# A change to a kernel

A Trainium2 kernel in Tile for eight cores. Each change is traced through the code before it is run; then its result is given, and at the end why.

## The inputs

From the reference program:

~~~python
kernel_name = 'mk_macaron_d1_jaxref_r8_9f22a4'
_drawn_inputs = setup_float32
def setup_float32(seed: int=0):
    np.random.seed(seed)
    _w = jnp.asarray
    def _L0_attn_setup():
        import jax, jax.numpy as jnp
        import numpy as np
        N_HEAD = 32
        ROPE_BASE = 10000.0
        def _rope_cos_sin(T, n_elem, dtype):
            theta = 1.0 / ROPE_BASE ** (jnp.arange(0, n_elem, 2, dtype=dtype) / n_elem)
            seq_idx = jnp.arange(T, dtype=dtype)
            idx_theta = jnp.outer(seq_idx, theta)
            idx_theta2 = jnp.concatenate([idx_theta, idx_theta], axis=-1)
            return (jnp.cos(idx_theta2), jnp.sin(idx_theta2))
        def _apply_rope(x, cos, sin):
            d2 = x.shape[-1] // 2
            rot = jnp.concatenate([-x[..., d2:], x[..., :d2]], axis=-1)
            return x * cos + rot * sin
        key = jax.random.key(0)
        k1, k2, k3, k4 = jax.random.split(key, 4)
        B, T, C = (1, 256, 512)
        s_in = 1.0 / np.sqrt(C)
        return {'x': jax.random.normal(k1, (B, T, C), jnp.float32), 'w_attn': jax.random.normal(k2, (3 * C, C), jnp.float32) * s_in, 'w_proj': jax.random.normal(k3, (C, C), jnp.float32) * s_in, 'adapter_wte': jax.random.normal(k4, (10, C), jnp.float32), 'gating': jnp.ones((1,), jnp.float32)}
    _L0_attn_in = _L0_attn_setup()
    def _L0_ffn_setup():
        import jax, jax.numpy as jnp
        import numpy as np
        HIDDEN = 512
        INTER = 1376
        def _ternary_quantize(w):
            scale = jnp.mean(jnp.abs(w))
            return jnp.clip(jnp.round(w / scale), -1.0, 1.0) * scale
        key = jax.random.key(0)
        kx, kg, ku, kd = jax.random.split(key, 4)
        x = jax.random.normal(kx, (2, 256, HIDDEN), dtype=jnp.float32)
        w_gate = _ternary_quantize(jax.random.normal(kg, (INTER, HIDDEN), dtype=jnp.float32) * 0.02)
        w_up = _ternary_quantize(jax.random.normal(ku, (INTER, HIDDEN), dtype=jnp.float32) * 0.02)
        w_down = _ternary_quantize(jax.random.normal(kd, (HIDDEN, INTER), dtype=jnp.float32) * 0.02)
        return {'x': x, 'w_gate': w_gate, 'w_up': w_up, 'w_down': w_down}
    _L0_ffn_in = _L0_ffn_setup()
    _d = {'L0_attn_x': _L0_attn_in['x'], 'L0_attn_w_attn': _L0_attn_in['w_attn'], 'L0_attn_w_proj': _L0_attn_in['w_proj'], 'L0_attn_adapter_wte': _L0_attn_in['adapter_wte'], 'L0_attn_gating': _L0_attn_in['gating'], 'L0_ffn_w_gate': _L0_ffn_in['w_gate'], 'L0_ffn_w_up': _L0_ffn_in['w_up'], 'L0_ffn_w_down': _L0_ffn_in['w_down']}
    _x0 = _d['L0_attn_x']
    _d['L0_attn_x'] = jax.random.normal(jax.random.fold_in(jax.random.key(0), 1), (4, 512, 512), dtype=_x0.dtype)
    del _x0
    return _d
def setup_float32(seed=0):
    import zlib
    import numpy as np
    out = dict(_drawn_inputs(seed))
    spreads = {}
    factors = {}
    for name, (base, spread) in spreads.items():
        noise = np.random.default_rng([zlib.crc32(name.encode()), seed]).standard_normal(out[name].shape)
        drawn = base * np.exp(spread * noise) if base else spread * noise
        out[name] = jnp.asarray(drawn.astype(out[name].dtype))
    for name, factor in factors.items():
        out[name] = (out[name] * factor).astype(out[name].dtype)
    return out
def setup_inputs():
    return {k: jnp.asarray(v).astype(jnp.bfloat16) for k, v in setup_float32(0).items()}
~~~

## The kernel

This version passes the check below.

~~~python
import numpy as np
import ml_dtypes
import concourse.bass as bass
import concourse.tile as tile
from concourse import mybir
from concourse.libnrt import (
    PhysicalAddress,
    get_dma_mask_from_physical,
    logical_to_physical_core_id,
)
BF = mybir.dt.bfloat16
F32 = mybir.dt.float32
I8 = mybir.dt.int8
ALU = mybir.AluOpType
AF = mybir.ActivationFunctionType
AX = mybir.AxisListType
LIMIT = 16.0 * 64.0**2
HF = 0.5 - 2.0**-17
I_TILES = [i * 128 for i in range(8)] + [992, 1120, 1248]
def input_shard_spec():
    return {"L0_attn_x": (("core_a", "core_b"), None, None)}
def _consts():
    ident = np.eye(128)
    r = np.arange(128)
    rot = r[:, None] == (r[None, :] ^ 8)
    mav = (r[:, None] // 16) == (r[None, :] // 16)
    tri = r[None, :] >= r[:, None]
    sel = np.zeros((128, 128))
    for a in range(10):
        sel[a, a::16] = 1
    par = np.stack([(r // 16) % 2 == 0, (r // 16) % 2 == 1], 1)
    ones = np.zeros((128, 2, 32))
    ones[:, 0, 0:16] = 1
    ones[:, 1, 16:32] = 1
    theta = 1.0 / 10000.0 ** (np.arange(0, 16, 2, dtype=np.float32) / np.float32(16))
    ang = np.outer(np.arange(512, dtype=np.float32), theta.astype(np.float32)).astype(np.float32)
    ang = np.concatenate([ang, ang], -1)
    cos, sin = np.cos(ang).T, np.sin(ang).T
    sgn = np.where(np.arange(16) < 8, -1.0, 1.0)[:, None]
    low = np.where(r[None, :] <= r[:, None], 3e38, -3e38)
    blk = r[:, None] // 16 == np.arange(32)[None, :]
    parts = [
        ident, rot, np.tile(cos, (8, 1)), np.tile(sin * sgn, (8, 1)), mav, tri, sel, par, ones.reshape(128, 64), low, blk
    ]
    names = ["ident", "rot", "cos", "sin", "mav", "tri", "sel", "par", "ones", "low", "blk"]
    offs, o = {}, 0
    for n, p in zip(names, parts):
        offs[n] = (o, o + p.shape[1])
        o += p.shape[1]
    return np.concatenate([p.astype(np.float32) for p in parts], 1).astype(ml_dtypes.bfloat16), offs
def kernel(tc, ins, outs):
    nc = tc.nc
    x, w_attn, w_proj = ins["L0_attn_x"], ins["L0_attn_w_attn"], ins["L0_attn_w_proj"]
    adapter, gating = ins["L0_attn_adapter_wte"], ins["L0_attn_gating"]
    w_gate, w_up, w_down = ins["L0_ffn_w_gate"], ins["L0_ffn_w_up"], ins["L0_ffn_w_down"]
    out = outs[0]
    cdata, coff = _consts()
    cdram = nc.inline_tensor(cdata, name="cdata")
    from contextlib import ExitStack
    with ExitStack() as es:
        P = es.enter_context(tc.sbuf_pool(name="persist", bufs=1))
        W = es.enter_context(tc.sbuf_pool(name="work", bufs=2))
        PR = es.enter_context(tc.sbuf_pool(name="probs", bufs=11))
        ordered = {
            mybir.EngineType.PE,
            mybir.EngineType.Activation,
            mybir.EngineType.DVE,
            mybir.EngineType.Pool,
            mybir.EngineType.SP,
        }
        pT = es.enter_context(tc.psum_pool(name="pT", bufs=2))
        pS = es.enter_context(tc.psum_pool(name="pS", bufs=2))
        pC = es.enter_context(tc.psum_pool(name="pC", bufs=2))
        def T(shape, dt=BF, name=None):
            return P.tile(shape, dt, name=name)
        xn_in = [T([128, 2, 4, 128], name=f"xn_in{p}") for p in range(2)]
        y_in = [T([128, 2, 2, 128], name=f"y_in{p}") for p in range(2)]
        every = [T([128, 8, 512], name=f"every{p}") for p in range(2)]
        part1 = ExitStack()
        part1.enter_context(tc.manual_schedule(engines=ordered))
        consts = T([128, cdata.shape[1]], name="consts")
        cid = coff["rot"][0]
        def C(n, rows=128):
            a, b = coff[n]
            return consts[0:rows, a:b]
        ident = C("ident")
        wrm = T([128, 512], name="wrm")
        nc.vector.memset(wrm[:], 0.0)
        neghalf = T([128, 1], F32, name="neghalf")
        nc.vector.memset(neghalf[:], -0.5)
        euler = T([128, 1], F32, name="euler")
        nc.vector.memset(euler[:], 2.718281828459045)
        onesf = T([128, 128], name="onesf")
        nc.vector.memset(onesf[:], 1.0)
        nhf = T([128, 1], F32, name="nhf")
        nc.vector.memset(nhf[:], -HF)
        dummy = T([1, 1], F32, name="dummy")
        ha = nc.scalar.partition_id() % 2
        xt = T([128, 2, 512], name="xt")
        for p in range(2):
            nc.scalar.dma_start(out=xt[:, p, :], in_=x[0, bass.ds(ha * 128 + p * 256, 128), :])
        nc.scalar.dma_start(out=consts[:, 0:cid], in_=cdram[:, 0:cid])
        nc.scalar.activation(out=dummy[:], in_=neghalf[0:1, :], func=AF.Silu)
        wgT = T([128, 4, 1376], name="wgT")
        wuT = T([128, 4, 1376], name="wuT")
        wdT = T([128, 11, 512], name="wdT")
        def load_gu(i0, i1):
            for w, t in ((w_gate, wgT), (w_up, wuT)):
                nc.sync.dma_start_transpose(out=t[:, :, i0:i1], in_=w[i0:i1, :])
        def load_d(a, n):
            i0 = I_TILES[a]
            nc.sync.dma_start_transpose(out=wdT[:, a : a + n, :], in_=w_down[:, i0 : i0 + n * 128])
        load_gu(0, 256)
        load_gu(256, 512)
        load_gu(512, 1024)
        load_d(0, 4)
        load_gu(1024, 1376)
        load_d(4, 4)
        load_d(8, 3)
        hs = nc.sync.partition_id() % 2
        waT = T([128, 3, 4, 256], name="waT")
        wvT = waT[:, 2]
        for w in (1, 0, 2):
            nc.sync.dma_start_transpose(out=waT[:, w], in_=w_attn[bass.ds(hs * 256 + w * 512, 256), :])
        nc.sync.dma_start(out=consts[:, cid:], in_=cdram[:, cid:])
        ad = T([10, 512], name="ad")
        nc.sync.dma_start(out=ad[:], in_=adapter[:, :])
        gt = T([128, 1], name="gt")
        nc.sync.dma_start(out=gt[:], in_=gating.rearrange("(a b) -> a b", a=1).broadcast_to([128, 1]))
        wp = T([128, 4, 512], name="wp")
        nc.sync.dma_start(out=wp[:], in_=w_proj.rearrange("(b p) c -> p b c", p=128))
        def layernorm_T(src, dst, src2=None):
            st = W.tile([128, 6], F32, name="st")
            mv = W.tile([128, 2], F32, name="mv")
            rs = W.tile([128, 1], F32, name="rs")
            xn = W.tile([128, 512], BF, name="xn")
            nc.vector.bn_stats(out=st[:], in_=src)
            nc.vector.bn_aggr(out=mv[:], in_=st[:])
            nc.vector.tensor_scalar(rs[:], mv[:, 1:2], 1e-5, None, op0=ALU.add)
            nc.gpsimd.tensor_tensor(out=rs[:], in0=rs[:], in1=neghalf[:], op=ALU.pow)
            yield
            nc.vector.tensor_scalar(xn[:], src if src2 is None else src2, mv[:, 0:1], rs[:], op0=ALU.subtract, op1=ALU.mult)
            ps = pT.tile([128, 4, 128], BF, name="ptx", tag="pT")
            for k in range(4):
                nc.tensor.transpose(ps[:, k, :], xn[:, k * 128 : k * 128 + 128], ident)
            yield
            nc.vector.tensor_copy(out=dst, in_=ps[:])
        def run(*gens):
            gens = list(gens)
            while gens:
                for g in list(gens):
                    if next(g, StopIteration) is StopIteration:
                        gens.remove(g)
        def ffn_mm(its, xnT, nt, pool, cols=None):
            ps = pool.tile([128, len(its), 2, nt], F32, name="gu", tag="pS" if pool is pS else "pT")
            for c in cols or (slice(0, nt),):
                for a, it in enumerate(its):
                    i0 = I_TILES[it]
                    for w, wt in enumerate((wgT, wuT)):
                        for k in range(4):
                            nc.tensor.matmul(
                                ps[:, a, w, c],
                                lhsT=wt[:, k, i0 : i0 + 128],
                                rhs=xnT(k, c),
                                start=k == 0,
                                stop=k == 3,
                            )
            return ps
        def ffn_act(ps, its, nt):
            q = len(its)
            shp = [128, q, nt]
            nm = f"{q * nt}"
            s = W.tile(shp, F32, name="silu", tag="silu" + nm)
            v = W.tile(shp, F32, name="vv", tag="vv" + nm)
            c = W.tile(shp, F32, name="clip", tag="clip" + nm)
            w8 = W.tile(shp, I8, name="w8", tag="w8" + nm)
            g, u = ps[:, :, 0, :], ps[:, :, 1, :]
            nc.scalar.activation(out=s[:], in_=g, func=AF.Silu, scale=1.0 / 128)
            nc.vector.tensor_tensor(out=v[:], in0=s[:], in1=u, op=ALU.mult)
            nc.vector.tensor_scalar(c[:], v[:], -HF, 0.0, op0=ALU.add, op1=ALU.max)
            nc.vector.scalar_tensor_tensor(out=w8[:], in0=v[:], scalar=HF, in1=c[:], op0=ALU.add, op1=ALU.min)
            return w8
        def ffn_body(groups, mm, nt, iq, down):
            w8s = []
            for i in range(len(groups) + 2):
                if i < len(groups):
                    w8s.append(ffn_act(mm(i), groups[i], nt))
                if 1 <= i <= len(groups):
                    its = groups[i - 1]
                    nc.scalar.mul(out=iq[:, its[0] : its[0] + len(its), :], in_=w8s[i - 1][:], mul=128.0)
                if i >= 2:
                    down(groups[i - 2])
                yield
        def ffn_out(ps, resid, dst, half=None, n=512):
            c = W.tile([128, n], F32, name="clip2", tag=f"clip2{n}")
            w8 = W.tile([128, n], I8, name="w82", tag=f"w82{n}")
            nc.scalar.activation(out=c[:], in_=ps, func=AF.Relu, bias=nhf[:], scale=1.0)
            nc.vector.scalar_tensor_tensor(out=w8[:], in0=ps, scalar=HF, in1=c[:], op0=ALU.add, op1=ALU.min)
            yield
            nc.vector.scalar_tensor_tensor(out=dst, in0=w8[:], scalar=0.5, in1=resid, op0=ALU.mult, op1=ALU.add)
            if half is not None:
                yield
                nc.scalar.mul(out=half, in_=w8[:], mul=0.5)
        IT_PAIRS = [[0, 1], [2, 3], [4, 5], [6, 7], [8, 9], [10]]
        warm = pS.tile([128, 512], F32, name="warm", tag="pS")
        for i in range(12):
            nc.tensor.matmul(warm[:], lhsT=wrm[:, 0:128], rhs=wrm[:], start=True, stop=True)
        xnT1 = T([128, 4, 2, 128], name="xnT1")
        run(*[layernorm_T(xt[:, p, :], xnT1[:, :, p, :]) for p in range(2)])
        nc.gpsimd.memset(every[0][:].bitcast(F32), 0.0)
        nc.gpsimd.memset(every[1][:].bitcast(F32), 0.0)
        vz = T([128, 4, 8, 96], name="vz")
        nc.gpsimd.memset(vz[:].bitcast(F32), 0.0)
        pa = [T([128, 32, 16], name=f"pa{p}") for p in range(2)]
        for p in range(2):
            nc.gpsimd.memset(pa[p][:].bitcast(F32), 0.0)
        nc.gpsimd.memset(wdT[0:32, 8, :], 0.0)
        iq1 = [T([128, 11, 128], name=f"iq1{t}") for t in range(2)]
        x1 = T([128, 2, 512], F32, name="x1")
        acc = [pC.tile([128, 512], F32, name=f"down{t}", tag="pC") for t in range(2)]
        w8s, pools = {}, [0]
        def M(t, i):
            pools[0] += 1
            pool = pS if pools[0] % 2 else pT
            w8s[t, i] = ffn_mm(IT_PAIRS[i], lambda k, c: xnT1[:, k, t, c], 128, pool)
        def A(t, i):
            w8s[t, i] = ffn_act(w8s[t, i], IT_PAIRS[i], 128)
        def U(t, i):
            M(t, i)
            A(t, i)
        def V(t, i):
            its = IT_PAIRS[i]
            nc.scalar.mul(out=iq1[t][:, its[0] : its[0] + len(its), :], in_=w8s.pop((t, i))[:], mul=128.0)
        def D(t, *pairs):
            for i in pairs:
                for it in IT_PAIRS[i]:
                    nc.tensor.matmul(
                        acc[t][:], lhsT=iq1[t][:, it, :], rhs=wdT[:, it, :], start=it == 0, stop=it == 10
                    )
        U(0, 0), U(0, 1), V(0, 0), U(1, 0), V(0, 1), U(1, 1), V(1, 0), U(0, 2), V(1, 1), U(0, 3), V(0, 2)
        D(0, 0, 1), U(1, 2), V(0, 3), U(0, 4), V(1, 2), U(0, 5), V(0, 4), U(1, 3), V(0, 5)
        D(0, 2, 3), U(1, 4), V(1, 3), D(0, 4, 5)
        def me(arm):
            lg = arm.logical
            base = lg - lg % 8
            phys = lambda r: logical_to_physical_core_id(base + r, arm.node_id_4, trn_type="TRN2")
            return lg % 8, phys
        def masks(ps, pds):
            taken, res = 0, []
            per = 16 // len(pds)
            for pd in pds:
                free = get_dma_mask_from_physical(ps, pd) & ~taken
                mine = [e for e in range(16) if free >> e & 1][:per]
                assert len(mine) == per, (ps, pd, free)
                m = sum(1 << e for e in mine)
                taken |= m
                res.append(m)
            return res
        def transfer(src, dst, pd, mask, sem):
            pa = PhysicalAddress.from_phys(pd)
            return bass.RemoteDMATransfer(
                dma_engine_mask=mask,
                srcs=[src],
                dsts=[bass.Dst(dst, rid=pa.rid, pnc=pa.pnc, write_sem=sem)],
            )
        def pair_send(parts, sem, acquire):
            for arm in tc.SwitchCoreId([mybir.EngineType.Pool], n=128):
                rank, phys = me(arm)
                h = rank % 2
                ps = phys(rank)
                members = [rank - h, rank - h + 1]
                ms = masks(ps, [phys(m) for m in members])
                trs = []
                for dh, (m, mask) in enumerate(zip(members, ms)):
                    src, dst = parts(h, dh)
                    trs.append(transfer(src, dst, phys(m), mask, sem.sem))
                cc.remote_dma_fused(trs)
            cc.wait_inc(sem, 16, acquire=[acquire])
        xnT2 = [T([128, 4, 128], name=f"xnT2{p}") for p in range(2)]
        wpT = T([128, 4, 512], name="wpT")
        def wp_T():
            for k2 in range(2):
                ps = pT.tile([128, 2, 4, 128], BF, name="ptw", tag="pT")
                for k in range(2):
                    for b in range(4):
                        kk = 2 * k2 + k
                        nc.tensor.transpose(ps[:, k, b, :], wp[:, b, kk * 128 : kk * 128 + 128], ident)
                nc.scalar.copy(out=wpT[:, 2 * k2 : 2 * k2 + 2, :], in_=ps[:].rearrange("p k b o -> p k (b o)"))
                yield
        def send_xn(p):
            pair_send(lambda h, dh: (xnT2[p][:], xn_in[p][:, h]), cc.sems[p], xn_in[p][:])
        half1 = T([128, 2, 512], name="half1")
        out0, out1 = (ffn_out(acc[p][:], xt[:, p, :], x1[:, p, :], half1[:, p, :] if p else None) for p in range(2))
        ln0, ln1 = (layernorm_T(x1[:, p, :], xnT2[p][:]) for p in range(2))
        adT = T([128, 4, 10], name="adT")
        akb = T([128, 2, 8, 16], name="akb")
        av = T([10, 256], name="av")
        avb = T([128, 2, 128], name="avb")
        def adapter_kv():
            ps = pT.tile([128, 4, 16], BF, name="ptad", tag="pT")
            for kc in range(4):
                nc.tensor.transpose(ps[:, kc, 0:10], ad[:, kc * 128 : kc * 128 + 128], ident[0:10, 0:10])
            nc.vector.tensor_copy(out=adT[:], in_=ps[:, :, 0:10])
            yield
            psk = pT.tile([128, 2, 10], F32, name="psk", tag="pT")
            for c in range(2):
                for kc in range(4):
                    nc.tensor.matmul(
                        psk[:, c, :],
                        lhsT=waT[:, 1, kc, c * 128 : c * 128 + 128],
                        rhs=adT[:, kc, :],
                        start=kc == 0,
                        stop=kc == 3,
                    )
            nc.vector.memset(akb[:], 0.0)
            for c in range(2):
                nc.vector.tensor_tensor(
                    out=akb[:, c, :, 0:10],
                    in0=psk[:, c, :].unsqueeze(1).broadcast_to([128, 8, 10]),
                    in1=C("mav").rearrange("p (h a) -> p h a", h=8)[:, :, 0:10],
                    op=ALU.mult,
                )
            yield
            psv = pT.tile([128, 256], F32, name="psv", tag="pT")
            for kc in range(4):
                nc.tensor.matmul(psv[0:10], lhsT=adT[:, kc, :], rhs=wvT[:, kc], start=kc == 0, stop=kc == 3)
            nc.vector.tensor_scalar(av[:], psv[0:10], gt[0:10], None, op0=ALU.mult)
            yield
            psv2 = pT.tile([128, 2, 128], F32, name="psv2", tag="pT")
            nc.tensor.matmul(psv2[:], lhsT=C("sel", 10), rhs=av[:], start=True, stop=True)
            nc.vector.tensor_tensor(
                out=avb[:], in0=psv2[:], in1=C("mav").unsqueeze(1).broadcast_to([128, 2, 128]), op=ALU.mult
            )
            yield
        q8 = T([128, 2, 512], name="q8")
        kz = T([128, 2, 2, 512], name="kz")
        parf = T([128, 2], F32, name="parf")
        sqs = T([128, 2, 2, 512], name="sqs")
        ones = C("ones").rearrange("p (a b) -> p a b", a=2)
        tri = C("tri")
        yT = [T([128, 2, 2, 128], name=f"yT{p}") for p in range(2)]
        paT = [T([128, 2, 256], name=f"paT{p}") for p in range(2)]
        def vproj(p):
            xi = xn_in[p]
            for b in range(2):
                ps = pT.tile([128, 8, 2, 16], F32, name="psv_", tag="pT")
                for kc in range(4):
                    nc.tensor.matmul(ps[:], lhsT=xi[:, b, kc, :], rhs=wvT[:, kc], start=kc == 0, stop=kc == 3)
                dst = vz[:, 2 * p + b].rearrange("p a (e y) -> p a e y", e=2)
                (nc.vector.tensor_copy if p else nc.scalar.copy)(out=dst[:, :, :, 0:16], in_=ps[:])
                yield
        def qk(p, w):
            xi = xn_in[p]
            tok = slice(p * 256, p * 256 + 256)
            ps = pT.tile([128, 2, 256], F32, name="psqk", tag="pT")
            for c in range(2):
                for kc in range(4):
                    nc.tensor.matmul(
                        ps[:, c, :],
                        lhsT=waT[:, w, kc, c * 128 : c * 128 + 128],
                        rhs=xi[:, :, kc, :],
                        start=kc == 0,
                        stop=kc == 3,
                    )
            raw = W.tile([128, 2, 256], BF, name="raw")
            nc.scalar.copy(out=raw[:], in_=ps[:])
            if p:
                nc.gpsimd.tensor_tensor(out=sqs[:, 1 - w, :, tok], in0=raw[:], in1=raw[:], op=ALU.mult)
            else:
                nc.scalar.activation(out=sqs[:, 1 - w, :, tok], in_=raw[:], func=AF.Square)
            yield
            ps2 = pT.tile([128, 2, 256], F32, name="psrot", tag="pT")
            nc.tensor.matmul(ps2[:], lhsT=C("rot"), rhs=raw[:], start=True, stop=True)
            t1 = W.tile([128, 2, 256], BF, name="t1")
            t2 = W.tile([128, 2, 256], BF, name="t2")
            cos, sin = (C(n)[:, tok].unsqueeze(1).broadcast_to([128, 2, 256]) for n in ("cos", "sin"))
            (nc.gpsimd if p or not w else nc.vector).tensor_tensor(out=t1[:], in0=raw[:], in1=cos, op=ALU.mult)
            nc.vector.tensor_tensor(out=t2[:], in0=ps2[:], in1=sin, op=ALU.mult)
            if w == 0:
                nc.vector.tensor_tensor(out=q8[:, :, tok], in0=t1[:], in1=t2[:], op=ALU.add)
            else:
                nc.vector.tensor_tensor(out=t1[:], in0=t1[:], in1=t2[:], op=ALU.add)
                nc.vector.tensor_scalar(kz[:, :, 0, tok], t1[:], C("par")[:, 0:1], None, op0=ALU.mult)
                if p:
                    nc.vector.tensor_scalar(kz[:, :, 1, tok], t1[:], C("par")[:, 1:2], None, op0=ALU.mult)
                else:
                    nc.scalar.activation(out=kz[:, :, 1, tok], in_=t1[:], func=AF.Copy, scale=parf[:, 1:2])
            yield
        def adapter_attn(p):
            ps = pT.tile([128, 2, 16, 16], F32, name="psas", tag="pT")
            for b in range(2):
                for c in range(2):
                    nc.tensor.matmul(
                        ps[:, b, 8 * c : 8 * c + 8, :],
                        lhsT=q8[:, c, (2 * p + b) * 128 : (2 * p + b + 1) * 128],
                        rhs=akb[:, c],
                        start=True,
                        stop=True,
                    )
            s = ps[:].rearrange("p b h a -> p (b h) a")[:, :, 0:10]
            mx = W.tile([128, 32], F32, name="amx")
            e = W.tile([128, 32, 10], F32, name="aexp")
            nc.vector.tensor_reduce(out=mx[:], in_=s, axis=AX.X, op=ALU.max)
            nc.vector.tensor_tensor(
                out=e[:], in0=s, in1=mx[:].unsqueeze(2).broadcast_to([128, 32, 10]), op=ALU.subtract
            )
            yield
            nc.scalar.activation(out=e[:], in_=e[:], func=AF.Exp, scale=512.0**-0.5)
            sm = W.tile([128, 32], F32, name="asum")
            yield
            nc.vector.tensor_reduce(out=sm[:], in_=e[:], axis=AX.X, op=ALU.add)
            nc.vector.reciprocal(out=sm[:], in_=sm[:])
            nc.vector.tensor_tensor(
                out=pa[p][:, :, 0:10], in0=e[:], in1=sm[:].unsqueeze(2).broadcast_to([128, 32, 10]), op=ALU.mult
            )
            yield
            pst = pT.tile([128, 2, 2, 128], BF, name="ptpa", tag="pT")
            for b in range(2):
                for c in range(2):
                    nc.tensor.transpose(
                        pst[:, c, b, :],
                        pa[p][:, b * 16 + c * 8 : b * 16 + c * 8 + 8, :].rearrange("p h a -> p (h a)"),
                        ident,
                    )
            nc.vector.tensor_copy(out=paT[p][:], in_=pst[:].rearrange("p c b q -> p c (b q)"))
            yield
        ssm = T([64, 2, 2], F32, name="ssm")
        flag = T([1, 1], mybir.dt.int32, name="flag")
        esc = T([128, 2], F32, name="esc")
        guard = {}
        def bounds(p):
            ps = pT.tile([64, 2, 256], F32, name="ssq", tag="pT")
            for w in range(2):
                for c in range(2):
                    nc.tensor.matmul(
                        ps[32 * c : 32 * c + 32, w, :],
                        lhsT=C("blk"),
                        rhs=sqs[:, w, c, p * 256 : p * 256 + 256],
                        start=True,
                        stop=True,
                        tile_position=(0, 32 * c),
                    )
            nc.vector.tensor_reduce(out=ssm[:, p, :], in_=ps[:], axis=AX.X, op=ALU.max)
        def decide(p):
            b2 = W.tile([64, 2], F32, name="b2")
            ok = W.tile([64, 1], BF, name="ok")
            if p:
                nc.vector.tensor_tensor(out=b2[:], in0=ssm[:, 0, :], in1=ssm[:, 1, :], op=ALU.max)
            bb = b2 if p else ssm[:, 0, :]
            nc.vector.tensor_scalar(ok[:], bb[:, 0:1], bb[:, 1:2], LIMIT, op0=ALU.mult, op1=ALU.is_le)
            ps = pT.tile([128, 1], F32, name="cnt", tag="pT")
            nc.tensor.matmul(ps[:], lhsT=onesf[0:64, :], rhs=ok[:], start=True, stop=True)
            nc.vector.tensor_scalar(esc[:, p : p + 1], ps[:], 63.5, 0.25, op0=ALU.is_gt, op1=ALU.mult)
            if p:
                nc.vector.tensor_scalar(flag[:], ps[0:1], 63.5, None, op0=ALU.is_lt)
        def load_flag():
            guard["rv"] = nc.values_load(
                flag[:],
                engines=(mybir.EngineType.Pool, mybir.EngineType.PE, mybir.EngineType.DVE),
                min_val=0,
                max_val=1,
                skip_runtime_bounds_check_because="a comparison",
            )
        def exact(p):
            with tc.If(guard["rv"] > 0):
                for b in range(2):
                    for c in range(2):
                        nk = (2 * p + b + 1) * 128
                        q0 = (2 * p + b) * 128
                        acc = pC.tile([128, 128], F32, name="accx", tag="pC")
                        for hd in range(8):
                            m, hi = hd // 2, hd % 2
                            rows = slice(32 * m, 32 * m + 32)
                            ps = pS.tile([128, 512], F32, name="sx", tag="pS")
                            nc.tensor.matmul(
                                ps[:, 0:nk],
                                lhsT=q8[rows, c, q0 : q0 + 128],
                                rhs=kz[rows, c, hi, 0:nk],
                                start=True,
                                stop=True,
                                tile_position=(32 * m, 0),
                            )
                            nc.vector.tensor_tensor(
                                out=ps[:, nk - 128 : nk], in0=ps[:, nk - 128 : nk], in1=C("low"), op=ALU.min
                            )
                            mx = W.tile([128, 1], F32, name="mxx")
                            z = W.tile([128, 1], F32, name="zx")
                            ex = W.tile([128, 512], F32, name="ex", tag="clip2512")
                            pr = W.tile([128, 512], BF, name="prx", tag="xn")
                            nc.vector.tensor_reduce(out=mx[:], in_=ps[:, 0:nk], axis=AX.X, op=ALU.max)
                            nc.vector.tensor_scalar(
                                ex[:, 0:nk], ps[:, 0:nk], mx[:], 0.25, op0=ALU.subtract, op1=ALU.mult
                            )
                            nc.gpsimd.tensor_tensor(
                                out=ex[:, 0:nk], in0=euler[:].broadcast_to([128, nk]), in1=ex[:, 0:nk], op=ALU.pow
                            )
                            nc.vector.tensor_reduce(out=z[:], in_=ex[:, 0:nk], axis=AX.X, op=ALU.add)
                            nc.vector.reciprocal(out=z[:], in_=z[:])
                            nc.vector.tensor_scalar(pr[:, 0:nk], ex[:, 0:nk], z[:], None, op0=ALU.mult)
                            pt = pT.tile([128, 4, 128], BF, name="ptxx", tag="pT")
                            for kb in range(nk // 128):
                                nc.tensor.transpose(pt[:, kb, :], pr[:, kb * 128 : kb * 128 + 128], ident)
                            prT = W.tile([128, 4, 128], BF, name="prT", tag="raw")
                            nc.vector.tensor_copy(out=prT[:, 0 : nk // 128], in_=pt[:, 0 : nk // 128])
                            for kb in range(nk // 128):
                                nc.tensor.matmul(
                                    acc[32 * m : 32 * m + 32, :],
                                    lhsT=vz[:, kb, 4 * c + m, 32 * hi : 32 * hi + 32],
                                    rhs=prT[:, kb, :],
                                    start=hi == 0 and kb == 0,
                                    stop=hi == 1 and kb == nk // 128 - 1,
                                    tile_position=(0, 32 * m),
                                    skip_group_check=True,
                                )
                        ax = W.tile([128, 128], F32, name="ax")
                        nc.vector.tensor_copy(out=ax[:], in_=acc[:])
                        ya = pT.tile([128, 128], F32, name="yax", tag="pT")
                        nc.tensor.matmul(
                            ya[:], lhsT=avb[:, c, :], rhs=paT[p][:, c, b * 128 : b * 128 + 128], start=True, stop=True
                        )
                        nc.vector.tensor_tensor(out=yT[p][:, b, c, :], in0=ax[:], in1=ya[:], op=ALU.add)
        def scores(p, c, u, un):
            e = u % 2
            tot = un[-1][3] + un[-1][2]
            ps = pS.tile([128, 2, 512], F32, name="sc", tag="pS")
            for kb, qs, n, off in un:
                for hi in range(2):
                    m = 2 * (u // 2) + hi
                    rows = slice(32 * m, 32 * m + 32)
                    nc.tensor.matmul(
                        ps[:, hi, off : off + n],
                        lhsT=kz[rows, c, e, kb * 128 : kb * 128 + 128],
                        rhs=q8[rows, c, 256 * p + qs : 256 * p + qs + n],
                        start=True,
                        stop=True,
                        tile_position=(32 * m, 0),
                    )
            pr = PR.tile([128, 2, 512], BF, name="pr")
            nc.scalar.activation(out=pr[:, :, 0:tot], in_=ps[:, :, 0:tot], func=AF.Exp, scale=esc[:, p : p + 1])
            if un[0][0] == 2 * p:
                d = pr[:].rearrange("p h (b x) -> p h b x", x=256)[:, :, :, 0:128]
                nc.vector.tensor_tensor(
                    out=d, in0=d, in1=tri.unsqueeze(1).unsqueeze(1).broadcast_to([128, 2, 2, 128]), op=ALU.mult
                )
            return pr
        def nosync(after, before):
            tc.add_manual_dep(
                after.ins,
                before.ins.name,
                mybir.DependencyInfo(mybir.DependencyClass.NoSync, mybir.DependencyReason.DATA),
                reason="accumulation start",
            )
        firsts = {}
        def pv(p, c, un, prs, nz):
            nkb = 2 * p + 2
            for kb, qs, n, off in un:
                for hi in range(2):
                    for z in range(2):
                        for m in range(4):
                            mm = nc.tensor.matmul(
                                nz[32 * m : 32 * m + 32, z, qs : qs + n],
                                lhsT=ones[:, hi, :] if z else vz[:, kb, 4 * c + m, 32 * hi : 32 * hi + 32],
                                rhs=prs[2 * (m // 2) + hi][:, m % 2, off : off + n],
                                start=kb == 0 and hi == 0 and z == 0,
                                stop=kb == nkb - 1 and hi == 1,
                                tile_position=(0, 32 * m),
                                skip_group_check=True,
                            )
                            if kb == 0 and hi == 0 and z == 0:
                                firsts[p, c, m] = mm
                            else:
                                nosync(mm, firsts[p, c, m])
        def norm(p, c, nz):
            ya = pT.tile([128, 256], F32, name="ya", tag="pT")
            nc.tensor.matmul(ya[:], lhsT=avb[:, c, :], rhs=paT[p][:, c, :], start=True, stop=True)
            rz = W.tile([128, 256], F32, name="rz")
            nc.scalar.activation(out=rz[:], in_=nz[:, 1, :], func=AF.Ln)
            last = nc.scalar.activation(out=rz[:], in_=rz[:], func=AF.Exp, scale=-1.0)
            nc.vector.tensor_tensor(out=rz[:], in0=nz[:, 0, :], in1=rz[:], op=ALU.mult)
            nc.vector.tensor_tensor(
                out=yT[p][:, :, c, :],
                in0=rz[:].rearrange("p (b q) -> p b q", b=2),
                in1=ya[:].rearrange("p (b q) -> p b q", b=2),
                op=ALU.add,
            )
            return last
        SHAPES = [
            [[(0, 0, 256, 0), (1, 128, 128, 256)]],
            [[(0, 0, 256, 0), (1, 0, 256, 256)], [(2, 0, 256, 0), (3, 128, 128, 256)]],
        ]
        batches = [(p, c, un) for p in range(2) for c in range(2) for un in SHAPES[p]]
        nzs = {}
        def attention(plan):
            def flush(late):
                (p, c, un), prs = late
                if un is SHAPES[p][0]:
                    nzs[p, c] = pC.tile([128, 2, 256], F32, name="nz", tag="pC")
                pv(p, c, un, prs, nzs[p, c])
            late = None
            for b, (p, c, un) in enumerate(batches):
                prs = []
                for m in range(4):
                    prs.append(scores(p, c, m, un))
                    if m == 1 and late:
                        flush(late)
                    for f in plan.pop((b, m), ()):
                        f()
                late = (p, c, un), prs
            flush(late)
            assert not plan, plan
        def send_y(p):
            pair_send(lambda h, dh: (yT[p][:, dh], y_in[p][:, h]), cc.sems[2 + p], y_in[p][:])
        x2 = T([128, 2, 512], F32, name="x2")
        fin = T([128, 2, 512], name="fin")
        xnT3 = [T([128, 4, 128], name=f"xnT3{p}") for p in range(2)]
        def proj(p, pj, start):
            for kc in range(4):
                nc.tensor.matmul(
                    pj[:],
                    lhsT=y_in[p][:, kc // 2, kc % 2, :],
                    rhs=wpT[:, kc, :],
                    start=start and kc == 0,
                    stop=kc == 3,
                )
        def proj_ln0():
            pj = pT.tile([128, 512], F32, name="pj", tag="pT")
            proj(0, pj, True)
            nc.vector.tensor_tensor(out=x2[:, 0, :], in0=pj[:], in1=x1[:, 0, :], op=ALU.add)
            yield from layernorm_T(x2[:, 0, :], xnT3[0][:])
        def proj_ln1():
            pj = pC.tile([128, 512], F32, name="pj", tag="pC")
            nc.tensor.matmul(pj[:], lhsT=ident, rhs=xt[:, 1, :], start=True, stop=False)
            nc.tensor.matmul(pj[:], lhsT=ident, rhs=half1[:, 1, :], start=False, stop=False)
            yield
            proj(1, pj, False)
            nc.scalar.copy(out=x2[:, 1, :], in_=pj[:])
            yield from layernorm_T(pj[:], xnT3[1][:], x2[:, 1, :])
        def ffn2(p):
            iq2 = W.tile([128, 11, 128], BF, name="iq2")
            ac = pC.tile([128, 512], F32, name="dn2", tag="pC")
            def down(its):
                for it in its:
                    nc.tensor.matmul(ac[:], lhsT=iq2[:, it, :], rhs=wdT[:, it, :], start=it == 0, stop=it == 10)
            yield from ffn_body(
                IT_PAIRS,
                lambda i: ffn_mm(IT_PAIRS[i], lambda k, c: xnT3[p][:, k, c], 128, pT if i % 2 else pS),
                128,
                iq2,
                down,
            )
            yield from ffn_out(ac[:], x2[:, p, :], fin[:, p, :])
        def gather(p):
            for arm in tc.SwitchCoreId([mybir.EngineType.Pool], n=128):
                rank, phys = me(arm)
                if rank != 0:
                    ps, pd = phys(rank), phys(0)
                    cc.remote_dma_fused(
                        [transfer(fin[:, p, :], every[p][:, rank], pd, get_dma_mask_from_physical(ps, pd), cc.sems[4 + p].sem)]
                    )
                else:
                    n_eng = sum(bin(get_dma_mask_from_physical(phys(r), phys(0))).count("1") for r in range(1, 8))
                    cc.wait_inc(cc.sems[4 + p], n_eng, acquire=[every[p][:]])
            nc.sync.dma_start(out=out[0, 256 * p : 256 * p + 128, :], in_=fin[:, p, :])
            for r in range(1, 8):
                t0 = 256 * p + (r % 2) * 128
                nc.sync.dma_start(out=out[r // 2, t0 : t0 + 128, :], in_=every[p][:, r, :])
        def chain(*gs):
            for g in gs:
                yield from g
        akv, a0, a1 = adapter_kv(), adapter_attn(0), adapter_attn(1)
        q0, q1, k0, k1, v0, v1 = qk(0, 0), qk(1, 0), qk(0, 1), qk(1, 1), vproj(0), vproj(1)
        l0, l1 = proj_ln0(), proj_ln1()
        def st(*gs):
            return [lambda g=g: next(g, None) for g in gs]
        def bd(p):
            return [lambda: bounds(p), lambda: decide(p)]
        def dense(n):
            ps = pS.tile([128, 512], F32, name="warm", tag="pS")
            for _ in range(n):
                nc.tensor.matmul(ps[:], lhsT=wrm[:, 0:128], rhs=wrm[:], start=True, stop=True)
        wpt = wp_T()
        next(out0)
        M(1, 5)
        D(1, 0, 1)
        V(1, 4)
        run(out0)
        next(ln0)
        cc = es.enter_context(
            tc.collective(
                replica_groups=[list(range(8))],
                shared_outs=[t[:] for t in (*xn_in, *y_in, *every)],
                sems=6,
            )
        )
        A(1, 5)
        D(1, 2, 3)
        V(1, 5)
        nc.scalar.preload_act_table_set("natural_log_exp_and_others")
        dense(3)
        next(ln0)
        run(ln0)
        send_xn(0)
        D(1, 4, 5)
        next(out1)
        next(out1)
        next(ln1)
        run(wpt)
        dense(2)
        nc.vector.tensor_copy(out=parf[:], in_=C("par"))
        next(k0)
        next(ln1)
        run(ln1)
        send_xn(1)
        next(q0)
        for f in st(k0, v0, q0) + [lambda: bounds(0)] + st(k1, akv, v0) + [lambda: decide(0)] + st(q1, akv, k1, q1):
            f()
        for f in st(akv, akv, akv):
            f()
        run(out0)
        run(out1)
        part1.close()
        plan = {
            (0, 0): bd(1),
            (0, 1): st(v1),
            (0, 2): st(v1),
            (0, 3): st(a0),
            (1, 0): st(a0),
            (1, 1): st(a0),
            (1, 2): st(a0),
            (1, 3): [load_flag],
            (2, 0): [lambda: norm(0, 0, nzs[0, 0])],
            (2, 2): [lambda: norm(0, 1, nzs[0, 1])],
            (3, 0): [lambda: exact(0), lambda: send_y(0)],
            (3, 1): st(a1),
            (3, 2): st(a1),
            (3, 3): st(a1),
            (4, 0): st(a1),
            (4, 2): [lambda: norm(1, 0, nzs[1, 0])],
            (4, 3): st(l0),
            (5, 0): st(l0),
            (5, 2): st(l0),
        }
        attention(plan)
        last_exp = norm(1, 1, nzs[1, 1])
        for g in (akv, a0, a1, q0, q1, k0, k1, v0, v1, l0, wpt):
            assert next(g, None) is None
        es.enter_context(tc.issue_after(last_exp.ins))
        nc.scalar.preload_act_table(AF.Silu)
        f0, f1 = ffn2(0), ffn2(1)
        next(f0)
        exact(1)
        send_y(1)
        next(l1)
        next(f0)
        next(f0)
        next(l1)
        next(f0)
        next(l1)
        next(f0)
        next(f0)
        run(l1)
        run(f0)
        gather(0)
        run(f1)
        gather(1)
~~~

## The check

Each version is built for the chip and then run in the instruction-level simulator with its race detector on. The run must end, and the outputs must be finite and agree with the reference within bounds. A version can fail by a data race, a semaphore race, a deadlock, NaN or inf, wrong values, a read of memory that it has not written, or a refusal by the build. The simulator fills memory that was never written with NaN and refuses most reads of bytes that still belong to an earlier tile. Tile gives a tile its slot at its first write; tiles of one tag take their slots in the order in which the code first writes them, while other ready work may be reordered; a deadlock over slots is found when the kernel is built.

## Change 1, to the kernel above

~~~diff
--- before.py
+++ after.py
@@ -60,7 +60,7 @@
     with ExitStack() as es:
         P = es.enter_context(tc.sbuf_pool(name="persist", bufs=1))
         W = es.enter_context(tc.sbuf_pool(name="work", bufs=2))
-        PR = es.enter_context(tc.sbuf_pool(name="probs", bufs=11))
+        PR = es.enter_context(tc.sbuf_pool(name="probs", bufs=8))
         ordered = {
             mybir.EngineType.PE,
             mybir.EngineType.Activation,
@@ -463,11 +463,12 @@
             )
         def exact(p):
             with tc.If(guard["rv"] > 0):
+                accs = pC.tile([128, 4, 128], F32, name="accx", tag="pC")
                 for b in range(2):
                     for c in range(2):
                         nk = (2 * p + b + 1) * 128
                         q0 = (2 * p + b) * 128
-                        acc = pC.tile([128, 128], F32, name="accx", tag="pC")
+                        acc = accs[:, 2 * b + c, :]
                         for hd in range(8):
                             m, hi = hd // 2, hd % 2
                             rows = slice(32 * m, 32 * m + 32)
@@ -513,19 +514,19 @@
                                     skip_group_check=True,
                                 )
                         ax = W.tile([128, 128], F32, name="ax")
-                        nc.vector.tensor_copy(out=ax[:], in_=acc[:])
+                        nc.vector.tensor_copy(out=ax[:], in_=acc)
                         ya = pT.tile([128, 128], F32, name="yax", tag="pT")
                         nc.tensor.matmul(
                             ya[:], lhsT=avb[:, c, :], rhs=paT[p][:, c, b * 128 : b * 128 + 128], start=True, stop=True
                         )
                         nc.vector.tensor_tensor(out=yT[p][:, b, c, :], in0=ax[:], in1=ya[:], op=ALU.add)
         def scores(p, c, u, un):
-            e = u % 2
+            e = u // 2
             tot = un[-1][3] + un[-1][2]
             ps = pS.tile([128, 2, 512], F32, name="sc", tag="pS")
             for kb, qs, n, off in un:
                 for hi in range(2):
-                    m = 2 * (u // 2) + hi
+                    m = 2 * (u % 2) + hi
                     rows = slice(32 * m, 32 * m + 32)
                     nc.tensor.matmul(
                         ps[:, hi, off : off + n],
@@ -551,25 +552,25 @@
                 reason="accumulation start",
             )
         firsts = {}
-        def pv(p, c, un, prs, nz):
+        def pv(p, c, un, e, prs, nz):
             nkb = 2 * p + 2
             for kb, qs, n, off in un:
-                for hi in range(2):
-                    for z in range(2):
-                        for m in range(4):
-                            mm = nc.tensor.matmul(
-                                nz[32 * m : 32 * m + 32, z, qs : qs + n],
-                                lhsT=ones[:, hi, :] if z else vz[:, kb, 4 * c + m, 32 * hi : 32 * hi + 32],
-                                rhs=prs[2 * (m // 2) + hi][:, m % 2, off : off + n],
-                                start=kb == 0 and hi == 0 and z == 0,
-                                stop=kb == nkb - 1 and hi == 1,
-                                tile_position=(0, 32 * m),
-                                skip_group_check=True,
-                            )
-                            if kb == 0 and hi == 0 and z == 0:
-                                firsts[p, c, m] = mm
-                            else:
-                                nosync(mm, firsts[p, c, m])
+                for z in range(2):
+                    first = kb == 0 and e == 0 and z == 0
+                    for m in range(4):
+                        mm = nc.tensor.matmul(
+                            nz[32 * m : 32 * m + 32, z, qs : qs + n],
+                            lhsT=ones[:, e, :] if z else vz[:, kb, 4 * c + m, 32 * e : 32 * e + 32],
+                            rhs=prs[m // 2][:, m % 2, off : off + n],
+                            start=first,
+                            stop=kb == nkb - 1 and e == 1,
+                            tile_position=(0, 32 * m),
+                            skip_group_check=True,
+                        )
+                        if first:
+                            firsts[p, c, m] = mm
+                        else:
+                            nosync(mm, firsts[p, c, m])
         def norm(p, c, nz):
             ya = pT.tile([128, 256], F32, name="ya", tag="pT")
             nc.tensor.matmul(ya[:], lhsT=avb[:, c, :], rhs=paT[p][:, c, :], start=True, stop=True)
@@ -588,24 +589,24 @@
             [[(0, 0, 256, 0), (1, 128, 128, 256)]],
             [[(0, 0, 256, 0), (1, 0, 256, 256)], [(2, 0, 256, 0), (3, 128, 128, 256)]],
         ]
-        batches = [(p, c, un) for p in range(2) for c in range(2) for un in SHAPES[p]]
+        batches = [(p, c, un, e) for p in range(2) for c in range(2) for un in SHAPES[p] for e in range(2)]
         nzs = {}
         def attention(plan):
             def flush(late):
-                (p, c, un), prs = late
-                if un is SHAPES[p][0]:
+                (p, c, un, e), prs = late
+                if (p, c) not in nzs:
                     nzs[p, c] = pC.tile([128, 2, 256], F32, name="nz", tag="pC")
-                pv(p, c, un, prs, nzs[p, c])
+                pv(p, c, un, e, prs, nzs[p, c])
             late = None
-            for b, (p, c, un) in enumerate(batches):
+            for b, (p, c, un, e) in enumerate(batches):
                 prs = []
-                for m in range(4):
-                    prs.append(scores(p, c, m, un))
-                    if m == 1 and late:
-                        flush(late)
-                    for f in plan.pop((b, m), ()):
+                for m in range(2):
+                    prs.append(scores(p, c, 2 * e + m, un))
+                    for f in plan.pop(2 * b + m, ()):
                         f()
-                late = (p, c, un), prs
+                if late:
+                    flush(late)
+                late = (p, c, un, e), prs
             flush(late)
             assert not plan, plan
         def send_y(p):
@@ -708,37 +709,35 @@
         dense(2)
         nc.vector.tensor_copy(out=parf[:], in_=C("par"))
         next(k0)
+        next(q0)
+        next(k0)
         next(ln1)
         run(ln1)
         send_xn(1)
-        next(q0)
-        for f in st(k0, v0, q0) + [lambda: bounds(0)] + st(k1, akv, v0) + [lambda: decide(0)] + st(q1, akv, k1, q1):
+        for f in [lambda: next(q0, None), lambda: bounds(0)] + st(v0, v0) + [lambda: decide(0)] + st(k1, akv, q1):
             f()
-        for f in st(akv, akv, akv):
-            f()
-        run(out0)
         run(out1)
         part1.close()
         plan = {
-            (0, 0): bd(1),
-            (0, 1): st(v1),
-            (0, 2): st(v1),
-            (0, 3): st(a0),
-            (1, 0): st(a0),
-            (1, 1): st(a0),
-            (1, 2): st(a0),
-            (1, 3): [load_flag],
-            (2, 0): [lambda: norm(0, 0, nzs[0, 0])],
-            (2, 2): [lambda: norm(0, 1, nzs[0, 1])],
-            (3, 0): [lambda: exact(0), lambda: send_y(0)],
-            (3, 1): st(a1),
-            (3, 2): st(a1),
-            (3, 3): st(a1),
-            (4, 0): st(a1),
-            (4, 2): [lambda: norm(1, 0, nzs[1, 0])],
-            (4, 3): st(l0),
-            (5, 0): st(l0),
-            (5, 2): st(l0),
+            0: st(akv),
+            1: st(k1, akv),
+            2: st(q1, akv),
+            3: bd(1) + st(akv),
+            4: st(v1, a0),
+            5: st(v1, a0),
+            6: st(a0) + [lambda: norm(0, 0, nzs[0, 0])],
+            7: st(a0),
+            8: [load_flag],
+            10: [lambda: norm(0, 1, nzs[0, 1])],
+            12: [lambda: exact(0), lambda: send_y(0)],
+            13: st(a1),
+            14: st(a1),
+            15: st(a1),
+            16: st(a1),
+            18: [lambda: norm(1, 0, nzs[1, 0])],
+            20: st(l0),
+            21: st(l0),
+            23: st(l0),
         }
         attention(plan)
         last_exp = norm(1, 1, nzs[1, 1])
~~~

### Trace

1. The hunks, in order.
 - `PR` bufs go from 11 to 8: SBUF tag `pr`, [128, 2, 512] bf16.
 - `exact`: one `accs` [128, 4, 128] F32 (2 KiB, one PSUM bank, tag pC) replaces four `accx` tiles, and `acc` becomes a slice of it.
 - `scores`: `e = u // 2`, `m = 2 * (u % 2) + hi`. This touches the kz/q8 row groups.
 - `pv`: takes `e`, drops the `hi` loop, and uses `prs[m // 2][:, m % 2]`.
 - `batches`: gains `e`, giving 12 batches. `flush` moves after both units, and the plan keys become `2 * b + m`.
 - Part 1: q0's first step and k0's second move before ln1's steps. The akv, k1 and q1 steps shrink, and `run(out0)` goes.
 - `plan`: rewritten with keys 0 to 23.

2. `PR` slots. A batch makes two `pr` tiles. In batch b the late pair (b-1) is still unread until the flush, so 2 + 2 = 4 tiles are live, against 8 slots. In batch 11 the count is the same. SBUF use falls. This closes.

3. `scores` indices. Batch e=0 passes u = 0, 1, so e = 0 and m = {0,1}, then {2,3}. Batch e=1 passes u = 2, 3, so e = 1 and m = {0,1}, then {2,3}. In `pv`, m=3 reads `prs[1][:, 1]`, which is u%2 = 1, hi = 1 and row group 3. `kz[rows, c, e]` pairs with `vz[..., 32*e : 32*e+32]` and `ones[:, e, :]`. The parity meaning is kept: e used to be u%2, paired with `hi` in `pv`. The two hi matmuls write `ps[:, hi]`, 2 KiB each, so different row tiles stay in different banks. This closes.

4. Accumulation flags in `pv`. Does a second start clear partial sums in the nz bank? nz is [128, 2, 256] F32, one bank. `first = kb == 0 and e == 0 and z == 0` holds once per (p, c, m), over the whole 256 columns of z=0. The z=1 matmul then finds its bits clear and overwrites, as the Trainium skill's PSUM page states for a first_mm clear of bank × quadrant. For p=1 the order is un0 e0 (kb 0,1), un0 e1, un1 e0 (kb 2,3), un1 e1. Only the first contains the start, and `nosync` holds the others behind it. This closes.

5. Flush timing and nz. Batch 0 has no late. Batch 1 (keys 2, 3) flushes batch 0 and creates nz[0,0]. Batch 2 (keys 4, 5) flushes batch 1 and completes nz[0,0]. Batch 3 (6, 7) flushes batch 2 and creates nz[0,1]. Batch 4 (8, 9) flushes batch 3 and completes it. Batch 5 (10, 11) flushes batch 4 and creates nz[1,0]. Batch 8 (16, 17) flushes batch 7 and completes nz[1,0]. Batch 9 (18, 19) flushes batch 8 and creates nz[1,1]. `norm(0, 0)` at 6, `norm(0, 1)` at 10 and `norm(1, 0)` at 18 all come after their last `pv`. This closes for nz.

6. pC slots (2). After part 1, first writes run nz00, nz01, nz10, accs(0), nz11, accs(1), pj, then dn2 for f0 and for f1. At key 12 nz10 is unfinished, while nz01 was read at key 10, so one slot is free for accs. nz11 then takes the slot accs leaves. After `norm(1, 1)`, `exact(1)` gets a slot, then pj, then dn2 at f0's third step. At most two are live at once. No cycle.

7. `accs` in one bank. Group (b, c) starts quadrant m at hi=0, kb=0, clearing bits over the full bank × that quadrant. The earlier group's quadrant m had ended six or more heads before, and W, pS and pT have two slots, so it cannot be overtaken that far. Data is not cleared, only bits. The DVE copy of `acc` against the next PE write in that bank is one tensor between two engines, which gets serialized. This closes.

8. Part 1 moves. k0 seg 1, q0 seg 1, k0 seg 2 use `raw` twice over two slots, and k0 seg 2 reads the first. `xn_in[0]` was acquired by `send_xn(0)`, already issued, so no new circular wait with `send_xn(1)` appears. `bounds(0)` needs sqs for w=1 (k0 seg 1) and w=0 (q0 seg 1); both precede it. The first `run(out0)` had already exhausted out0, so the dropped call did nothing.

9. Steps of each generator against the plan.
 - akv has 4 segments. Part 1 does adT, key 0 akb, key 1 av, key 2 avb, and key 3 ends it.
 - k1's second segment is at key 1 and q1's at key 2; q8 for p=1 is first read in batch 4 (key 8 onward) and kz for p=1 in batch 6 (key 12 onward).
 - `bounds(1)` and `decide(1)` at key 3 come after both sqs writes.
 - `load_flag` at 8 follows, and `exact(0)` is at 12.
 - v1 at keys 4 and 5 fills vz blocks 2 and 3 before batch 4's `pv`.
 - akb (key 0) precedes a0 (key 4).
 - a1 at 13 to 16 has four segments before `norm(1, 0)` at 18.
 - l0 at 20, 21 and 23 has three.

10. Who writes `paT[0]` before `norm(0, 0)` reads it? `adapter_attn` has four segments: scores, max and subtract; then Exp; then sum, reciprocal and `pa[p]`; then the transposes with `nc.vector.tensor_copy(out=paT[p][:], ...)`. The a0 calls are key 4 (seg 1), key 5 (seg 2), key 6 (seg 3) and key 7 (seg 4). The part 1 list holds no a0. Key 6 is `st(a0) + [lambda: norm(0, 0, nzs[0, 0])]`, so `norm(0, 0)` runs after seg 3 and before seg 4. Its second line is `nc.tensor.matmul(ya[:], lhsT=avb[:, c, :], rhs=paT[p][:, c, :], ...)`.

11. Could another write supply those bytes? `paT` comes from `T([128, 2, 256], ...)` with no memset, unlike `pa`, `vz` and `every`. The only writer is seg 4 of `adapter_attn(0)`. Dependencies follow code order, so the later copy becomes a write that must follow this read, not one the read waits for. Reordering cannot move the copy ahead of the matmul. In the old plan a0 had its fourth call at (1,2) and `norm(0, 0)` came at (2, 0), so the gap is new.

12. Consequence. `ya` for p=0, c=0 is formed from 256 columns of `paT[0][:, 0, :]` that nothing has written, on all 128 partitions. `persist` has one slot per name, so no earlier paT data is there. `norm(0, 1)` at key 10 and both p=1 norms are sound. If the read were let through, NaN would enter `yT[0][:, :, 0, :]` and then the output, but the unwritten read comes first.

13. Weighing. Slots, flags, head mapping and the other generators hold. One fault is certain on every schedule: `norm(0, 0)` at key 6 reads `paT[0]` one step before key 7 writes it. The forecast is a read of unwritten memory, with NaN as the less likely label for the same fault.

Verdict before the run: it reads memory that it has not written, or goes out of bounds (chance of passing: 3 in 100).

### Result

The version read memory that it had not written, or went out of bounds.

~~~text
concourse.bass_interp.WorkerFailure: Worker process crashed during simulation: 1 (exit code 1), 2 (exit code 1), 3 (exit code 1), 4 (exit code 1), 5 (exit code 1), 6 (exit code 1), 7 (exit code 1), 8 (exit code 1)
Worker 1 raised RuntimeError: Attempt to read data for sbuf tensor paT0_526 (id: 100) accessed memory that's uninitialized
(The other workers' errors are in this exception's `raised`, and on stderr.)
~~~

## Trying a fix

Steps 10 and 11 found it: `paT0` in the message is `paT[0]`, read by the `ya` matmul of `norm(0, 0)` at key 6, one key before `a0` writes it. The repair must place that norm after the fourth `st(a0)`.

~~~diff
--- before.py
+++ after.py
@@ -726,6 +726,6 @@
             4: st(v1, a0),
             5: st(v1, a0),
-            6: st(a0) + [lambda: norm(0, 0, nzs[0, 0])],
-            7: st(a0),
+            6: st(a0),
+            7: st(a0) + [lambda: norm(0, 0, nzs[0, 0])],
             8: [load_flag],
             10: [lambda: norm(0, 1, nzs[0, 1])],
~~~

At key 7 the fourth `a0` segment now precedes `norm(0, 0)`, and `avb` has been written at key 2. `nz[0, 0]` was completed after key 5, `nz[0, 1]` starts after key 7 in the other pC slot, and `nz[1, 0]` starts only after key 11, so two slots suffice. The p=1 norms already follow `a1`. What remains is a fault hidden by the early stop, perhaps in the shared `accs` bank or the moved first-part steps; none is visible in the code. Chance of passing: 87 in 100.

The patched version passed the check.

The run confirms that the fault is gone and that no second one stops the check; the patched version was not run on a chip. The patch cures the fault: the matmul in `norm(0, 0)` now depends on the copy into `paT[0]`. It adds no barrier and keeps every other part of the change. It gives up only the norm's place one key earlier. The p=1 norms needed no mending.

## Why change 1 failed

The deciding rule is from the code and the message: a dependency follows the order in which accesses are written, and a tile must be written before its first read. The old plan kept it by making the fourth `a0` call at (1, 2), ahead of the norm at (2, 0). On a chip (not run), the matmul would multiply leftover SBUF bytes by the nonzero blocks of `avb` and add the result into `yT[0][:, :, 0, :]`, which is sent.

The trace in hindsight. The forecast was right, and steps 10 and 11 decided it. The patched version, which differs from the failing one only in where `norm(0, 0)` stands, passes the check with the eight `PR` slots, the single-bank `accs`, the pC order and the moved part 1 steps in place. Whether the `exact` arm was executed is not shown, so the flags inside it in step 7 rest on the code and the Trainium skill's PSUM page. The trace named no second fault, and the run shows none.

To carry over. When generator steps and their consumers are re-keyed in a hand-written plan, count each generator's steps up to the consumer's key and check that the segment holding the write of every tile it reads has already been issued.
